# A change to a kernel

A Trainium2 kernel in raw Bass. Each change is traced through the code before it is run; then its result is given, and at the end why.

## The kernel

This version passes the check below.

~~~python
from contextlib import ExitStack
from itertools import combinations
import concourse.bass as bass
from concourse import mybir
F32 = mybir.dt.float32
F16 = mybir.dt.float16
F32R = mybir.dt.float32r
I32 = mybir.dt.int32
ALU = mybir.AluOpType
ACT = mybir.ActivationFunctionType
P = 128
QUAD = 32
PER_GRAM = P // QUAD
N_ONE_HOT = 9
PART_FROM = 3
WARM_UP = (20, 14)
TABLE_RING = 5
TABLE_K = 8
ACT_BLOCK = TABLE_K - 1
ONE_HOT_ROWS = 2048
def plan_tables(vocab):
    least = min(vocab)
    small = [f for f in range(len(vocab)) if vocab[f] == least and least % TABLE_K == 0 and least < ONE_HOT_ROWS]
    def runs_without(one_hot):
        runs = []
        for f in range(len(vocab)):
            if f in one_hot:
                continue
            if runs and runs[-1][-1] == f - 1 and len(runs[-1]) < 4:
                runs[-1].append(f)
            else:
                runs.append([f])
        return runs
    choices = [(*(f for f in fs if f != part), part) for fs in combinations(small, N_ONE_HOT) for part in fs]
    one_hot = min(choices, key=lambda fs: len(runs_without(fs)) + len(runs_without(fs[:-1])))
    return one_hot, runs_without(one_hot[:-1]), runs_without(one_hot)
def dlrm_tower_kernel(nc, bottom, ids, tables, w1, b1, w2, b2, w3, out):
    B, FEAT = ids.shape
    D = bottom.shape[1]
    N1, N2 = w1.shape[1], w2.shape[1]
    CHUNKS = B // P
    COLS = FEAT - 1
    TILES = -(-COLS // PER_GRAM)
    STAGED = TILES // 2
    LONG = COLS % PER_GRAM or PER_GRAM
    FIRST_TILE = [int(r >= LONG) for r in range(PER_GRAM)]
    FREE_ROW = STAGED * PER_GRAM + STAGED * PER_GRAM - LONG
    FREE = QUAD - FREE_ROW
    def place(f):
        t, r = divmod(f - 1, PER_GRAM)
        return r, FIRST_TILE[r] + t
    for f in range(1, FEAT):
        if place(f)[1] < STAGED:
            assert f <= FREE and f + STAGED * PER_GRAM <= FREE_ROW
    assert 2 * STAGED < TILES and COLS < QUAD
    GROUPS = P // PER_GRAM
    GSTEP = 128
    PER_UNIT = 8
    UNITS = GROUPS // PER_UNIT
    GRAM_ROWS = P - QUAD + COLS
    K1 = N1 // P
    PAIR_ROWS = FEAT * (FEAT - 1) // 2
    BANK = 512
    one_hot, *early_late = plan_tables([t.shape[0] for t in tables])
    runs = [early_late[c >= PART_FROM] for c in range(CHUNKS)]
    LAST = CHUNKS - 1
    *most, end_run = runs[LAST]
    runs[LAST] = [*most, end_run[:-1], end_run[-1:]]
    RUNS = [len(runs[c]) for c in range(CHUNKS)]
    LATE_RUNS = [2 * (c == LAST) for c in range(CHUNKS)]
    EARLY_RUNS = min(N_ONE_HOT - 1, RUNS[0])
    slot = {f: i for i, f in enumerate(f for run in runs[0] for f in run)}
    TBL_ROWS = tables[one_hot[0]].shape[0]
    TP = TBL_ROWS // TABLE_K
    TP16 = TP // 16 * 16
    BIAS_ROW = P - 1
    def chunks_of(n):
        return range(PART_FROM if n == N_ONE_HOT - 1 else 0, CHUNKS)
    def samples_of(n):
        return slice(chunks_of(n)[0] * P, B)
    pt_order = [("ids", 0), ("ids", 1)]
    for n in range(N_ONE_HOT):
        pt_order += [("ids", n + 2)] * (n + 2 < N_ONE_HOT) + [(0, n - 1)] * (0 < n <= EARLY_RUNS)
    pt_order += [(c, i) for c in range(CHUNKS) for i in range(RUNS[c]) if (c, i) >= (0, EARLY_RUNS)]
    with ExitStack() as ctx:
        def sb(name, shape, dt=F32):
            return ctx.enter_context(nc.sbuf_tensor(name, shape, dt))
        def ps(name, shape):
            return ctx.enter_context(nc.psum_tensor(name, shape, F32))
        def sem(name):
            return ctx.enter_context(nc.semaphore(name))
        ids_sb = sb("ids_sb", [P, CHUNKS * FEAT], I32)
        ids_h = sb("ids_h", [P, N_ONE_HOT, CHUNKS], F16)
        ids_b = sb("ids_b", [P, 2, B])
        row_i = sb("row_i", [P, TABLE_K], I32)
        row_f = sb("row_f", [P, TABLE_K])
        tbl = sb("tbl", [P, TABLE_RING, TABLE_K, D])
        high = sb("high", [P, 2, TABLE_K, D], F32R)
        low = sb("low", [P, 2, TABLE_K, D], F32R)
        hot = sb("hot", [P, 2, TABLE_K, B], F32R)
        away = sb("away", [P, B])
        rows = sb("rows", [P, 2, len(slot), D])
        ET = sb("ET", [P, CHUNKS, P, QUAD])
        Z = sb("Z", [P, 2, TILES, P])
        W1Z = sb("W1Z", [P, TILES - STAGED, N1])
        W1A = sb("W1A", [P, N1])
        W1B = sb("W1B", [P, N1])
        W1AB = sb("W1AB", [P, N1])
        W2S = sb("W2S", [P, K1, N2])
        W3S = sb("W3S", [P, N2])
        b2_sb = sb("b2_sb", [P, N2])
        ident = sb("ident", [P, P])
        ident_h = sb("ident_h", [P, P], F16)
        ones = sb("ones", [1, P])
        warm = sb("warm", [P, P], F16)
        bot = sb("bot", [P, CHUNKS, D])
        botT = sb("botT", [P, CHUNKS, P])
        H1T = sb("H1T", [P, K1, P])
        H2 = sb("H2", [P, N2])
        prod = sb("prod", [P, N2])
        y = sb("y", [P, CHUNKS])
        pT = [ps(f"pT{i}", [P, BANK]) for i in range(2)]
        pG = [ps(f"pG{i}", [P, PER_UNIT * GSTEP]) for i in range(2)]
        pH = ps("pH", [P, K1 * P])
        pF = ps("pF", [P, N2])
        spare_use = (LAST, RUNS[LAST] - 2)
        pH_last = pT[pt_order.index(spare_use) % 2]
        ids_in = sem("ids_in")
        tbl_in = [sem(f"tbl_in_{n}") for n in range(N_ONE_HOT)]
        bot_in = sem("bot_in")
        w1ab_in = sem("w1ab_in")
        weights_in = sem("weights_in")
        w1z_in = sem("w1z_in")
        rows_in = [[sem(f"rows_in_{c}_{i}") for i in range(RUNS[c])] for c in range(CHUNKS)]
        ident_zero = sem("ident_zero")
        ident_done = sem("ident_done")
        ident_h_done = sem("ident_h_done")
        row_i_done = sem("row_i_done")
        row_f_done = sem("row_f_done")
        ids_h_done = sem("ids_h_done")
        ids_spread = sem("ids_spread")
        ids_b_done = sem("ids_b_done")
        high_done = sem("high_done")
        low_done = sem("low_done")
        hot_done = sem("hot_done")
        away_done = sem("away_done")
        hot_act_done = sem("hot_act_done")
        looked_up = sem("looked_up")
        lookup_moved = sem("lookup_moved")
        pads_done = sem("pads_done")
        w1z_zeroed = sem("w1z_zeroed")
        w1ab_done = sem("w1ab_done")
        bot_transposed = sem("bot_transposed")
        bot_moved = sem("bot_moved")
        transposed = sem("transposed")
        et_act = sem("et_act")
        et_dve = sem("et_dve")
        grams = sem("grams")
        z_act = sem("z_act")
        z_dve = sem("z_dve")
        packed_long = sem("packed_long")
        packed_short = sem("packed_short")
        packed_pool = sem("packed_pool")
        warm_done = sem("warm_done")
        dense1 = sem("dense1")
        z_zeroed = sem("z_zeroed")
        ones_done = sem("ones_done")
        h1_done = sem("h1_done")
        dense2 = sem("dense2")
        h2_done = sem("h2_done")
        y_done = sem("y_done")
        out_done = sem("out_done")
        block = ctx.enter_context(nc.Block())
        def mover(i):
            return (et_dve, et_act)[i % 2]
        def moved_until(c, i):
            return sum(len(range(i % 2, RUNS[b], 2)) for b in range(c)) + i // 2 + 1
        def transposed_until(c, i):
            return sum(RUNS[:c]) + i + 1
        def pack(eng, c, r):
            return eng.dma_start(Z[QUAD * r + FREE_ROW:QUAD * (r + 1), c % 2, STAGED + FIRST_TILE[r]:2 * STAGED, :],
                                 Z[QUAD * r:QUAD * r + FREE, c % 2, FIRST_TILE[r]:STAGED, :])
        @block.sync
        def _(sp):
            sp.dma_start(ids_sb[:, :], ids.rearrange("(p c) f -> p (c f)", c=CHUNKS)).then_inc(ids_in, 16)
            for n, f in enumerate(one_hot):
                if n >= TABLE_RING:
                    sp.wait_ge(low_done, n - TABLE_RING + 1)
                t = tables[f].rearrange("(p k) d -> p k d", k=TABLE_K)
                sp.dma_start(tbl[0:TP16, n % TABLE_RING, :, :], t[0:TP16, :, :]).then_inc(tbl_in[n], 16)
                sp.dma_start(tbl[TP16:TP, n % TABLE_RING, :, :], t[TP16:TP, :, :]).then_inc(tbl_in[n], 16)
                if n == 1:
                    sp.dma_start(bot[:, :, :], bottom.rearrange("(p c) d -> p c d", c=CHUNKS)).then_inc(bot_in, 16)
            sp.dma_start(W1A[:, :], w1[0:D, :]).then_inc(w1ab_in, 16)
            sp.dma_start(W1B[:, :], w1[D + PAIR_ROWS:D + PAIR_ROWS + D, :]).then_inc(w1ab_in, 16)
            sp.wait_ge(w1z_zeroed, TILES - STAGED)
            for f in range(1, FEAT):
                r, t = place(f)
                to, row = (t, QUAD * r + FREE_ROW) if t < STAGED else (t - STAGED, QUAD * r)
                at = D + f * (f - 1) // 2
                sp.dma_start(W1Z[row:row + f, to, :], w1[at:at + f, :]).then_inc(w1z_in, 16)
            sp.dma_start(W1Z[BIAS_ROW:BIAS_ROW + 1, TILES - 1 - STAGED, :], b1.rearrange("(a n) -> a n", a=1)).then_inc(w1z_in, 16)
            sp.dma_start(b2_sb[:, :], b2.rearrange("(a n) -> a n", a=1).to_broadcast([P, N2])).then_inc(weights_in, 16)
            sp.dma_start(W2S[:, :, :], w2.rearrange("(k p) n -> p k n", p=P)).then_inc(weights_in, 16)
            sp.dma_start(W3S[:, :], w3.rearrange("n a -> a n").to_broadcast([P, N2])).then_inc(weights_in, 16)
            for c in range(CHUNKS):
                sp.wait_ge(z_dve, (c + 1) * UNITS)
                sp.wait_ge(z_act, (c + 1) * UNITS)
                for r in range(PER_GRAM - (c == LAST)):
                    pack(sp, c, r).then_inc(packed_long if r < LONG else packed_short, 16)
            sp.wait_ge(y_done, CHUNKS)
            sp.dma_start(out.rearrange("(p c) a -> p (c a)", c=CHUNKS), y[:, :]).then_inc(out_done, 16)
            sp.wait_ge(out_done, 16)
        @block.gpsimd
        def _(pool):
            pool.wait_ge(ident_zero, 1)
            pool.affine_select(out=ident[:, :], in_=ident[:, :], compare_op=ALU.not_equal, fill=1.0,
                               base=0, pattern=[[-1, P]], channel_multiplier=1).then_inc(ident_done, 1)
            pool.iota(row_i[:, :], pattern=[[1, TABLE_K]], base=0, channel_multiplier=TABLE_K).then_inc(row_i_done, 1)
            pool.wait_ge(ids_in, 16)
            for c in range(CHUNKS):
                for i, run in enumerate(runs[c]):
                    if c >= 2:
                        pool.wait_ge(transposed, transposed_until(c - 2, max(
                            j for j, before in enumerate(runs[c - 2]) if set(before) & set(run))))
                    for f in run:
                        pool.indirect_dma_start(
                            out=rows[:, c % 2, slot[f], :], out_offset=None, in_=tables[f][:, :],
                            in_offset=bass.IndirectOffsetOnAxis(ap=ids_sb[:, c * FEAT + f:c * FEAT + f + 1], axis=0),
                        ).then_inc(rows_in[c][i], 16)
            pool.wait_ge(z_dve, CHUNKS * UNITS)
            pool.wait_ge(z_act, CHUNKS * UNITS)
            pack(pool, LAST, PER_GRAM - 1).then_inc(packed_pool, 16)
        def move_run(engine_copy, eng, c, i):
            eng.wait_ge(transposed, transposed_until(c, i))
            f0, n = runs[c][i][0], len(runs[c][i])
            engine_copy(ET[:, c, :, f0:f0 + n].rearrange("d p f -> d f p"),
                        pT[pt_order.index((c, i)) % 2][:, 0:n * P].rearrange("d (f p) -> d f p", p=P)
                        ).then_inc(mover(i), 1)
        def move_gram(engine_copy, eng, c, u, half, moved):
            eng.wait_ge(grams, c * UNITS + u + 1)
            if c >= 2 and u == 0:
                eng.wait_ge(dense1, c - 1)
            src = pG[(c * UNITS + u) % 2][:, :].rearrange("m (j n) -> m j n", n=GSTEP)
            at = u * PER_UNIT * PER_GRAM
            for s in (2 * half, 2 * half + 1):
                for r in range(PER_GRAM):
                    n = len(range(r, COLS, PER_GRAM))
                    last = engine_copy(
                        Z[QUAD * r:QUAD * r + COLS, c % 2, FIRST_TILE[r]:FIRST_TILE[r] + n, at + s:at + PER_UNIT * PER_GRAM:PER_GRAM],
                        src[QUAD * s:QUAD * s + COLS, :, COLS * s + r:COLS * s + COLS:PER_GRAM].rearrange("m j t -> m t j"))
            last.then_inc(moved, 1)
        @block.scalar
        def _(act):
            def ids_and_high(n):
                act.wait_ge(ids_spread, n + 1)
                if n >= 2:
                    act.wait_ge(hot_done, (n - 1) * ACT_BLOCK)
                nc.scalar.copy(ids_b[:, n % 2, samples_of(n)],
                               pT[pt_order.index(("ids", n)) % 2][:, samples_of(n)]).then_inc(ids_b_done, 1)
                act.wait_ge(tbl_in[n], 32)
                if n >= 2:
                    act.wait_ge(looked_up, n - 1)
                nc.scalar.copy(high[0:TP, n % 2, :, :], tbl[0:TP, n % TABLE_RING, :, :]).then_inc(high_done, 1)
            def one_hot_block(n):
                act.wait_ge(ids_b_done, n + 1)
                if n:
                    act.wait_ge(hot_act_done, n)
                else:
                    act.wait_ge(row_f_done, 1)
                nc.scalar.activation(away[0:TP, samples_of(n)], ids_b[0:TP, n % 2, samples_of(n)], ACT.Abs, scale=-1.0,
                                     bias=row_f[0:TP, ACT_BLOCK:ACT_BLOCK + 1]).then_inc(away_done, 1)
                act.wait_ge(away_done, n + 1)
                if n >= 2:
                    act.wait_ge(looked_up, n - 1)
                nc.scalar.activation(hot[0:TP, n % 2, ACT_BLOCK, samples_of(n)], away[0:TP, samples_of(n)],
                                     ACT.Relu, scale=-1.0, bias=1.0).then_inc(hot_act_done, 1)
            def move_lookup(n):
                act.wait_ge(looked_up, n + 1)
                nc.scalar.copy(ET[:, chunks_of(n)[0]:CHUNKS, :, one_hot[n]].rearrange("d c p -> d (c p)"),
                               pG[n % 2][:, samples_of(n)]).then_inc(lookup_moved, 1)
            def zero_pads(c):
                nc.scalar.memzero(ET[:, c, :, FEAT:QUAD]).then_inc(pads_done, 1)
            ids_and_high(0)
            one_hot_block(0)
            for n in range(N_ONE_HOT):
                if n + 1 < N_ONE_HOT:
                    ids_and_high(n + 1)
                    one_hot_block(n + 1)
                if n:
                    move_lookup(n - 1)
                if n >= 2 and (n - 2) % 2 == 1 and n - 2 < EARLY_RUNS:
                    move_run(nc.scalar.copy, act, 0, n - 2)
                for t in range(2 * n, min(2 * n + 2, TILES - STAGED)):
                    nc.scalar.memzero(W1Z[:, t, :]).then_inc(w1z_zeroed, 1)
                if n == 3:
                    zero_pads(0)
            move_lookup(N_ONE_HOT - 1)
            def relu_h1(c):
                act.wait_ge(dense1, c + 1)
                half = K1 // 2
                for k in (0, half):
                    src = pH[:, k * P:(k + half) * P]
                    if c == LAST and k == half:
                        act.wait_ge(dense1, c + 2)
                        src = pH_last[:, 0:half * P]
                    nc.scalar.activation(H1T[:, k:k + half, :].rearrange("n k p -> n (k p)"),
                                         src, ACT.Relu).then_inc(h1_done, 1)
            def runs_of(c, first, end):
                for i in range(first, end):
                    if i % 2 == 1:
                        move_run(nc.scalar.copy, act, c, i)
            runs_of(0, max(N_ONE_HOT - 2, 0), RUNS[0])
            for c in range(CHUNKS):
                if c == 0:
                    act.wait_ge(z_zeroed, 1)
                    act.wait_ge(ones_done, 1)
                for u in range(UNITS):
                    move_gram(nc.scalar.copy, act, c, u, 1, z_act)
                if c + 1 < CHUNKS:
                    zero_pads(c + 1)
                before = RUNS[c + 1] - LATE_RUNS[c + 1] if c < LAST else 0
                runs_of(c + 1, 0, before)
                relu_h1(c)
                if c < LAST:
                    runs_of(c + 1, before, RUNS[c + 1])
        @block.vector
        def _(dve):
            nc.vector.memset(ident[:, :], 0.0).then_inc(ident_zero, 1)
            nc.vector.memset(warm[:, :], 0.0).then_inc(warm_done, 1)
            nc.vector.memset(Z[:, :, :, :], 0.0).then_inc(z_zeroed, 1)
            dve.wait_ge(ident_done, 1)
            nc.vector.tensor_copy(ident_h[:, :], ident[:, :]).then_inc(ident_h_done, 1)
            dve.wait_ge(row_i_done, 1)
            nc.vector.tensor_copy(row_f[:, :], row_i[:, :]).then_inc(row_f_done, 1)
            dve.wait_ge(ids_in, 16)
            ids_cf = ids_sb[:, :].rearrange("p (c f) -> p c f", f=FEAT)
            for n, f in enumerate(one_hot):
                nc.vector.tensor_copy(ids_h[:, n, :], ids_cf[:, :, f]).then_inc(ids_h_done, 1)
            dve.wait_ge(z_zeroed, 1)
            nc.vector.memset(Z[P - QUAD:P, :, TILES - 1, :], 1.0).then_inc(ones_done, 1)
            nc.vector.memset(ones[:, :], 1.0).then_inc(ones_done, 1)
            dve.wait_ge(row_f_done, 1)
            for n in range(N_ONE_HOT):
                dve.wait_ge(ids_b_done, n + 1)
                if n >= 2:
                    dve.wait_ge(looked_up, n - 1)
                for k in range(ACT_BLOCK):
                    if k == TABLE_K // 2:
                        dve.wait_ge(high_done, n + 1)
                        nc.vector.tensor_tensor(low[0:TP, n % 2, :, :], tbl[0:TP, n % TABLE_RING, :, :],
                                                high[0:TP, n % 2, :, :], ALU.subtract).then_inc(low_done, 1)
                    nc.vector.tensor_scalar(hot[0:TP, n % 2, k, samples_of(n)], ids_b[0:TP, n % 2, samples_of(n)],
                                            row_f[0:TP, k:k + 1], None, ALU.is_equal).then_inc(hot_done, 1)
                if n >= 2 and (n - 2) % 2 == 0 and n - 2 < EARLY_RUNS:
                    move_run(nc.vector.tensor_copy, dve, 0, n - 2)
            def dense3(c):
                dve.wait_ge(dense2, c + 1)
                if c == 0:
                    dve.wait_ge(weights_in, 3 * 16)
                if c:
                    dve.wait_ge(y_done, c)
                h2 = pF
                if c < LAST:
                    nc.vector.tensor_tensor(H2[:, :], pF[:, :], b2_sb[:, :], ALU.add).then_inc(h2_done, 1)
                    dve.wait_ge(h2_done, c + 1)
                    h2 = H2
                nc.vector.scalar_tensor_tensor(out=prod[:, :], in0=h2[:, :], scalar=0.0, in1=W3S[:, :],
                                               op0=ALU.max, op1=ALU.mult, accum_out=y[:, c:c + 1]).then_inc(y_done, 1)
            def runs_of(c, first, end):
                for i in range(first, end):
                    if i % 2 == 0:
                        move_run(nc.vector.tensor_copy, dve, c, i)
            runs_of(0, max(N_ONE_HOT - 2, 0), RUNS[0])
            dve.wait_ge(bot_transposed, 1)
            nc.vector.tensor_copy(botT[:, :, :].rearrange("d c p -> d (c p)"), pH[:, :]).then_inc(bot_moved, 1)
            dve.wait_ge(w1ab_in, 32)
            nc.vector.tensor_tensor(W1AB[:, :], W1A[:, :], W1B[:, :], ALU.add).then_inc(w1ab_done, 1)
            for c in range(CHUNKS):
                for u in range(UNITS):
                    move_gram(nc.vector.tensor_copy, dve, c, u, 0, z_dve)
                if c:
                    dense3(c - 1)
                if c + 1 < CHUNKS:
                    runs_of(c + 1, 0, RUNS[c + 1])
            dense3(CHUNKS - 1)
        @block.tensor
        def _(pe):
            def free_pt(use):
                k = pt_order.index(use)
                if k >= 2:
                    before = pt_order[k - 2]
                    if before[0] == "ids":
                        pe.wait_ge(ids_b_done, before[1] + 1)
                    else:
                        pe.wait_ge(mover(before[1]), moved_until(*before))
                return pT[k % 2]
            def spread_ids(n):
                pe.wait_ge(ids_h_done, n + 1)
                bank = free_pt(("ids", n))
                for c in chunks_of(n):
                    last = nc.tensor.matmul(bank[:, c * P:(c + 1) * P], ids_h[:, n, c:c + 1].to_broadcast([P, P]),
                                            ident_h[:, :], start=True, stop=True)
                last.then_inc(ids_spread, 1)
            def transpose_run(c, i):
                pe.wait_ge(rows_in[c][i], 16 * len(runs[c][i]))
                bank = free_pt((c, i))
                for x, f in enumerate(runs[c][i]):
                    last = nc.tensor.transpose(bank[:, x * P:(x + 1) * P], rows[:, c % 2, slot[f], :], ident[:, :])
                last.then_inc(transposed, 1)
            def dense_layer2(c):
                if 0 < c < LAST:
                    pe.wait_ge(h2_done, c)
                for k in range(K1):
                    if k % (K1 // 2) == 0:
                        pe.wait_ge(h1_done, 2 * c + k // (K1 // 2) + 1)
                    last = nc.tensor.matmul(pF[:, :], H1T[:, k, :], W2S[:, k, :],
                                            start=k == 0 and c < LAST, stop=k == K1 - 1)
                last.then_inc(dense2, 1)
            pe.wait_ge(warm_done, 1)
            for x in range(sum(WARM_UP)):
                if x == WARM_UP[0]:
                    pe.wait_ge(ident_h_done, 1)
                    spread_ids(0)
                    spread_ids(1)
                nc.tensor.matmul(pF[:, 0:P], warm[:, :], warm[:, :], start=True, stop=True)
            for n in range(N_ONE_HOT):
                if n == 1:
                    pe.wait_ge(bot_in, 16)
                    for c in range(CHUNKS):
                        last = nc.tensor.transpose(pH[:, c * P:(c + 1) * P], bot[:, c, :], ident[:, :])
                    last.then_inc(bot_transposed, 1)
                if n >= 2:
                    pe.wait_ge(lookup_moved, n - 1)
                half = TABLE_K // 2
                first, second = range(half), range(half, TABLE_K)
                for x, (part, blocks) in enumerate(((high, first), (low, first), (high, second), (low, second))):
                    if x < 2:
                        pe.wait_ge((high_done, low_done)[x], n + 1)
                    for k in blocks:
                        if part is high and k < ACT_BLOCK:
                            pe.wait_ge(hot_done, n * ACT_BLOCK + k + 1)
                        elif part is high:
                            pe.wait_ge(hot_act_done, n + 1)
                        last = nc.tensor.matmul(pG[n % 2][:, samples_of(n)], part[0:TP, n % 2, k, :],
                                                hot[0:TP, n % 2, k, samples_of(n)],
                                                start=x == 0 and k == 0, stop=x == 3 and k == TABLE_K - 1)
                last.then_inc(looked_up, 1)
                if n + 2 < N_ONE_HOT:
                    spread_ids(n + 2)
                if 0 < n <= EARLY_RUNS:
                    transpose_run(0, n - 1)
            for i in range(EARLY_RUNS, RUNS[0]):
                transpose_run(0, i)
            def dense_layer1(c, weights, acts, units=range(K1), first=False, last=False):
                for k in units:
                    bank, at, clears = pH, k, k == 0
                    if c == LAST and k >= K1 // 2:
                        bank, at, clears = pH_last, k - K1 // 2, k == K1 // 2
                    done = nc.tensor.matmul(bank[:, at * P:(at + 1) * P], weights[:, k * P:(k + 1) * P], acts,
                                            start=first and clears, stop=last, skip_group_check=True)
                return done
            def dense_layer1_bottom(c, units=range(K1)):
                if c:
                    pe.wait_ge(h1_done, 2 * c)
                else:
                    pe.wait_ge(bot_moved, 1)
                    pe.wait_ge(w1ab_done, 1)
                if c == LAST and K1 - 1 in units:
                    pe.wait_ge(mover(spare_use[1]), moved_until(*spare_use))
                dense_layer1(c, W1AB, botT[:, c, :], units, first=True)
            for c in range(CHUNKS):
                if c == CHUNKS - 1:
                    dense_layer1_bottom(c, range(K1 // 2))
                pe.wait_ge(pads_done, c + 1)
                for i in range(max(RUNS[c] - 2, 0), RUNS[c]):
                    pe.wait_ge(mover(i), moved_until(c, i))
                for u in range(UNITS):
                    k = c * UNITS + u
                    if k < 2 and c < PART_FROM:
                        pe.wait_ge(lookup_moved, N_ONE_HOT - (k % 2 != (N_ONE_HOT - 1) % 2))
                    elif k == 0:
                        pe.wait_ge(lookup_moved, N_ONE_HOT)
                    if k >= 2:
                        pe.wait_ge(z_dve, k - 1)
                        pe.wait_ge(z_act, k - 1)
                    for j in range(PER_UNIT):
                        s0 = PER_GRAM * (u * PER_UNIT + j)
                        four = ET[:, c, s0:s0 + PER_GRAM, :]
                        last = nc.tensor.matmul(pG[k % 2][0:GRAM_ROWS, j * GSTEP:j * GSTEP + PER_GRAM * COLS],
                                                four.rearrange("d s f -> d (s f)")[:, 0:GRAM_ROWS], four[:, :, 1:FEAT],
                                                start=True, stop=True)
                    last.then_inc(grams, 1)
                early = list(range(RUNS[c + 1] - LATE_RUNS[c + 1])) if c < LAST else []
                def next_run():
                    if early:
                        transpose_run(c + 1, early.pop(0))
                next_run()
                if c:
                    dense_layer2(c - 1)
                if c + 1 < LAST:
                    next_run()
                dense_layer1_bottom(c, range(K1 // 2, K1) if c == LAST else range(K1))
                next_run()
                if c == 0:
                    pe.wait_ge(weights_in, 3 * 16)
                    pe.wait_ge(ones_done, 1)
                    pe.wait_ge(w1z_in, 16 * (COLS + 1))
                pe.wait_ge(z_dve, (c + 1) * UNITS)
                pe.wait_ge(z_act, (c + 1) * UNITS)
                def pairs(t, units=range(K1), last=False):
                    return dense_layer1(c, W1Z[:, t - STAGED, :], Z[:, c % 2, t, :], units, last=last)
                for t in range(2 * STAGED, TILES):
                    pairs(t)
                    next_run()
                if c == 0:
                    next_run()
                if c == LAST:
                    pe.wait_ge(ones_done, 2)
                    pe.wait_ge(h2_done, c)
                    nc.tensor.matmul(pF[:, :], ones[0:1, :], b2_sb[0:1, :], start=True, stop=False)
                pe.wait_ge(packed_long, 16 * LONG * (c + 1))
                pairs(STAGED)
                next_run()
                pe.wait_ge(packed_short, 16 * ((PER_GRAM - LONG) * (c + 1) - (c == LAST)))
                if c == LAST:
                    pe.wait_ge(packed_pool, 16)
                end_tiles = range(STAGED + 1, 2 * STAGED)
                for units in ((range(K1 // 2), range(K1 // 2, K1)) if c == LAST else (range(K1),)):
                    for t in end_tiles:
                        done = pairs(t, units, last=t == end_tiles[-1])
                        if t != end_tiles[-1]:
                            next_run()
                    done.then_inc(dense1, 1)
                if c < LAST:
                    for i in range(RUNS[c + 1] - LATE_RUNS[c + 1], RUNS[c + 1]):
                        transpose_run(c + 1, i)
            dense_layer2(LAST)
def kernel(**inputs):
    import numpy as np
    import concourse.bacc as bacc
    from concourse.bass_utils import run_bass_kernel_spmd
    n_tables = sum(name.startswith("tbl_") for name in inputs)
    names = ["r_bottom_mlp_out", "ids"] + [f"tbl_{i}" for i in range(n_tables)] + ["W_top1", "b_top1", "W_top2", "b_top2", "W_top3"]
    nc = bacc.Bacc("TRN2", target_bir_lowering=False, num_devices=1)
    arrays, aps = {}, {}
    for name in names:
        a = np.ascontiguousarray(inputs[name])
        arrays[f"in_{name}"] = a
        aps[name] = nc.dram_tensor(f"in_{name}", a.shape, mybir.dt.from_np(a.dtype), kind="ExternalInput").ap()
    out = nc.dram_tensor("out_y", (inputs["ids"].shape[0], 1), F32, kind="ExternalOutput").ap()
    dlrm_tower_kernel(nc, aps["r_bottom_mlp_out"], aps["ids"], [aps[f"tbl_{i}"] for i in range(n_tables)],
                      aps["W_top1"], aps["b_top1"], aps["W_top2"], aps["b_top2"], aps["W_top3"], out)
    r = run_bass_kernel_spmd(nc, [arrays], core_ids=[0])
    return r.results[0]["out_y"]
~~~

## The check

Each version is built for the chip and then run in the instruction-level simulator with its race detector on. The run must end, and the outputs must be finite and agree with the reference within bounds. A version can fail by a data race, a semaphore race, a deadlock, NaN or inf, wrong values, a read of memory that it has not written, or a refusal by the build. The simulator fills memory that was never written with NaN and refuses most reads of bytes that still belong to an earlier tile.

## Change 1, to the kernel above

~~~diff
--- before.py
+++ after.py
@@ -12,7 +12,7 @@
 QUAD = 32
 PER_GRAM = P // QUAD
 N_ONE_HOT = 9
-PART_FROM = 3
+PART_FROM = 2
 WARM_UP = (20, 14)
 TABLE_RING = 5
 TABLE_K = 8
@@ -68,7 +68,8 @@
     runs[LAST] = [*most, end_run[:-1], end_run[-1:]]
     RUNS = [len(runs[c]) for c in range(CHUNKS)]
     LATE_RUNS = [2 * (c == LAST) for c in range(CHUNKS)]
-    EARLY_RUNS = min(N_ONE_HOT - 1, RUNS[0])
+    EARLY_RUNS = min(N_ONE_HOT - 2, RUNS[0])
+    DVE_LATER = max(N_ONE_HOT - 5, 0)
     slot = {f: i for i, f in enumerate(f for run in runs[0] for f in run)}
     TBL_ROWS = tables[one_hot[0]].shape[0]
     TP = TBL_ROWS // TABLE_K
@@ -79,7 +80,7 @@
     def samples_of(n):
         return slice(chunks_of(n)[0] * P, B)
     pt_order = [("ids", 0), ("ids", 1)]
-    for n in range(N_ONE_HOT):
+    for n in range(N_ONE_HOT - 1):
         pt_order += [("ids", n + 2)] * (n + 2 < N_ONE_HOT) + [(0, n - 1)] * (0 < n <= EARLY_RUNS)
     pt_order += [(c, i) for c in range(CHUNKS) for i in range(RUNS[c]) if (c, i) >= (0, EARLY_RUNS)]
     with ExitStack() as ctx:
@@ -122,7 +123,9 @@
         pT = [ps(f"pT{i}", [P, BANK]) for i in range(2)]
         pG = [ps(f"pG{i}", [P, PER_UNIT * GSTEP]) for i in range(2)]
         pH = ps("pH", [P, K1 * P])
-        pF = ps("pF", [P, N2])
+        pF = ps("pF", [P, BANK])
+        h2_psum = pF[:, 0:N2]
+        looked_up_psum = [pG[n % 2] for n in range(N_ONE_HOT - 1)] + [pF]
         spare_use = (LAST, RUNS[LAST] - 2)
         pH_last = pT[pt_order.index(spare_use) % 2]
         ids_in = sem("ids_in")
@@ -206,7 +209,7 @@
             for c in range(CHUNKS):
                 sp.wait_ge(z_dve, (c + 1) * UNITS)
                 sp.wait_ge(z_act, (c + 1) * UNITS)
-                for r in range(PER_GRAM - (c == LAST)):
+                for r in [r for r in range(PER_GRAM) if (c, r) != (LAST, LONG - 1)]:
                     pack(sp, c, r).then_inc(packed_long if r < LONG else packed_short, 16)
             sp.wait_ge(y_done, CHUNKS)
             sp.dma_start(out.rearrange("(p c) a -> p (c a)", c=CHUNKS), y[:, :]).then_inc(out_done, 16)
@@ -230,7 +233,7 @@
                         ).then_inc(rows_in[c][i], 16)
             pool.wait_ge(z_dve, CHUNKS * UNITS)
             pool.wait_ge(z_act, CHUNKS * UNITS)
-            pack(pool, LAST, PER_GRAM - 1).then_inc(packed_pool, 16)
+            pack(pool, LAST, LONG - 1).then_inc(packed_pool, 16)
         def move_run(engine_copy, eng, c, i):
             eng.wait_ge(transposed, transposed_until(c, i))
             f0, n = runs[c][i][0], len(runs[c][i])
@@ -247,7 +250,8 @@
                 for r in range(PER_GRAM):
                     n = len(range(r, COLS, PER_GRAM))
                     last = engine_copy(
-                        Z[QUAD * r:QUAD * r + COLS, c % 2, FIRST_TILE[r]:FIRST_TILE[r] + n, at + s:at + PER_UNIT * PER_GRAM:PER_GRAM],
+                        Z[QUAD * r:QUAD * r + COLS, c % 2, FIRST_TILE[r]:FIRST_TILE[r] + n,
+                          at + s:at + PER_UNIT * PER_GRAM:PER_GRAM],
                         src[QUAD * s:QUAD * s + COLS, :, COLS * s + r:COLS * s + COLS:PER_GRAM].rearrange("m j t -> m t j"))
             last.then_inc(moved, 1)
         @block.scalar
@@ -278,7 +282,7 @@
             def move_lookup(n):
                 act.wait_ge(looked_up, n + 1)
                 nc.scalar.copy(ET[:, chunks_of(n)[0]:CHUNKS, :, one_hot[n]].rearrange("d c p -> d (c p)"),
-                               pG[n % 2][:, samples_of(n)]).then_inc(lookup_moved, 1)
+                               looked_up_psum[n][:, samples_of(n)]).then_inc(lookup_moved, 1)
             def zero_pads(c):
                 nc.scalar.memzero(ET[:, c, :, FEAT:QUAD]).then_inc(pads_done, 1)
             ids_and_high(0)
@@ -295,7 +299,6 @@
                     nc.scalar.memzero(W1Z[:, t, :]).then_inc(w1z_zeroed, 1)
                 if n == 3:
                     zero_pads(0)
-            move_lookup(N_ONE_HOT - 1)
             def relu_h1(c):
                 act.wait_ge(dense1, c + 1)
                 half = K1 // 2
@@ -310,13 +313,15 @@
                 for i in range(first, end):
                     if i % 2 == 1:
                         move_run(nc.scalar.copy, act, c, i)
-            runs_of(0, max(N_ONE_HOT - 2, 0), RUNS[0])
+            runs_of(0, N_ONE_HOT - 2, RUNS[0])
             for c in range(CHUNKS):
                 if c == 0:
                     act.wait_ge(z_zeroed, 1)
                     act.wait_ge(ones_done, 1)
                 for u in range(UNITS):
                     move_gram(nc.scalar.copy, act, c, u, 1, z_act)
+                if c == 0:
+                    move_lookup(N_ONE_HOT - 1)
                 if c + 1 < CHUNKS:
                     zero_pads(c + 1)
                 before = RUNS[c + 1] - LATE_RUNS[c + 1] if c < LAST else 0
@@ -341,7 +346,7 @@
             nc.vector.memset(Z[P - QUAD:P, :, TILES - 1, :], 1.0).then_inc(ones_done, 1)
             nc.vector.memset(ones[:, :], 1.0).then_inc(ones_done, 1)
             dve.wait_ge(row_f_done, 1)
-            for n in range(N_ONE_HOT):
+            def one_hot_and_low(n):
                 dve.wait_ge(ids_b_done, n + 1)
                 if n >= 2:
                     dve.wait_ge(looked_up, n - 1)
@@ -352,7 +357,9 @@
                                                 high[0:TP, n % 2, :, :], ALU.subtract).then_inc(low_done, 1)
                     nc.vector.tensor_scalar(hot[0:TP, n % 2, k, samples_of(n)], ids_b[0:TP, n % 2, samples_of(n)],
                                             row_f[0:TP, k:k + 1], None, ALU.is_equal).then_inc(hot_done, 1)
-                if n >= 2 and (n - 2) % 2 == 0 and n - 2 < EARLY_RUNS:
+            for n in range(N_ONE_HOT - 1):
+                one_hot_and_low(n)
+                if n >= 2 and (n - 2) % 2 == 0 and n - 2 < min(EARLY_RUNS, DVE_LATER):
                     move_run(nc.vector.tensor_copy, dve, 0, n - 2)
             def dense3(c):
                 dve.wait_ge(dense2, c + 1)
@@ -360,22 +367,23 @@
                     dve.wait_ge(weights_in, 3 * 16)
                 if c:
                     dve.wait_ge(y_done, c)
-                h2 = pF
+                h2 = h2_psum
                 if c < LAST:
-                    nc.vector.tensor_tensor(H2[:, :], pF[:, :], b2_sb[:, :], ALU.add).then_inc(h2_done, 1)
+                    nc.vector.tensor_tensor(H2[:, :], h2_psum, b2_sb[:, :], ALU.add).then_inc(h2_done, 1)
                     dve.wait_ge(h2_done, c + 1)
-                    h2 = H2
-                nc.vector.scalar_tensor_tensor(out=prod[:, :], in0=h2[:, :], scalar=0.0, in1=W3S[:, :],
+                    h2 = H2[:, :]
+                nc.vector.scalar_tensor_tensor(out=prod[:, :], in0=h2, scalar=0.0, in1=W3S[:, :],
                                                op0=ALU.max, op1=ALU.mult, accum_out=y[:, c:c + 1]).then_inc(y_done, 1)
             def runs_of(c, first, end):
                 for i in range(first, end):
                     if i % 2 == 0:
                         move_run(nc.vector.tensor_copy, dve, c, i)
-            runs_of(0, max(N_ONE_HOT - 2, 0), RUNS[0])
+            runs_of(0, DVE_LATER, RUNS[0])
             dve.wait_ge(bot_transposed, 1)
             nc.vector.tensor_copy(botT[:, :, :].rearrange("d c p -> d (c p)"), pH[:, :]).then_inc(bot_moved, 1)
             dve.wait_ge(w1ab_in, 32)
             nc.vector.tensor_tensor(W1AB[:, :], W1A[:, :], W1B[:, :], ALU.add).then_inc(w1ab_done, 1)
+            one_hot_and_low(N_ONE_HOT - 1)
             for c in range(CHUNKS):
                 for u in range(UNITS):
                     move_gram(nc.vector.tensor_copy, dve, c, u, 0, z_dve)
@@ -409,12 +417,14 @@
                     last = nc.tensor.transpose(bank[:, x * P:(x + 1) * P], rows[:, c % 2, slot[f], :], ident[:, :])
                 last.then_inc(transposed, 1)
             def dense_layer2(c):
-                if 0 < c < LAST:
+                if c == 0:
+                    pe.wait_ge(lookup_moved, N_ONE_HOT)
+                elif c < LAST:
                     pe.wait_ge(h2_done, c)
                 for k in range(K1):
                     if k % (K1 // 2) == 0:
                         pe.wait_ge(h1_done, 2 * c + k // (K1 // 2) + 1)
-                    last = nc.tensor.matmul(pF[:, :], H1T[:, k, :], W2S[:, k, :],
+                    last = nc.tensor.matmul(h2_psum, H1T[:, k, :], W2S[:, k, :],
                                             start=k == 0 and c < LAST, stop=k == K1 - 1)
                 last.then_inc(dense2, 1)
             pe.wait_ge(warm_done, 1)
@@ -424,14 +434,7 @@
                     spread_ids(0)
                     spread_ids(1)
                 nc.tensor.matmul(pF[:, 0:P], warm[:, :], warm[:, :], start=True, stop=True)
-            for n in range(N_ONE_HOT):
-                if n == 1:
-                    pe.wait_ge(bot_in, 16)
-                    for c in range(CHUNKS):
-                        last = nc.tensor.transpose(pH[:, c * P:(c + 1) * P], bot[:, c, :], ident[:, :])
-                    last.then_inc(bot_transposed, 1)
-                if n >= 2:
-                    pe.wait_ge(lookup_moved, n - 1)
+            def look_up(n):
                 half = TABLE_K // 2
                 first, second = range(half), range(half, TABLE_K)
                 for x, (part, blocks) in enumerate(((high, first), (low, first), (high, second), (low, second))):
@@ -442,10 +445,19 @@
                             pe.wait_ge(hot_done, n * ACT_BLOCK + k + 1)
                         elif part is high:
                             pe.wait_ge(hot_act_done, n + 1)
-                        last = nc.tensor.matmul(pG[n % 2][:, samples_of(n)], part[0:TP, n % 2, k, :],
+                        last = nc.tensor.matmul(looked_up_psum[n][:, samples_of(n)], part[0:TP, n % 2, k, :],
                                                 hot[0:TP, n % 2, k, samples_of(n)],
                                                 start=x == 0 and k == 0, stop=x == 3 and k == TABLE_K - 1)
                 last.then_inc(looked_up, 1)
+            for n in range(N_ONE_HOT - 1):
+                if n == 1:
+                    pe.wait_ge(bot_in, 16)
+                    for c in range(CHUNKS):
+                        last = nc.tensor.transpose(pH[:, c * P:(c + 1) * P], bot[:, c, :], ident[:, :])
+                    last.then_inc(bot_transposed, 1)
+                if n >= 2:
+                    pe.wait_ge(lookup_moved, n - 1)
+                look_up(n)
                 if n + 2 < N_ONE_HOT:
                     spread_ids(n + 2)
                 if 0 < n <= EARLY_RUNS:
@@ -477,10 +489,8 @@
                     pe.wait_ge(mover(i), moved_until(c, i))
                 for u in range(UNITS):
                     k = c * UNITS + u
-                    if k < 2 and c < PART_FROM:
-                        pe.wait_ge(lookup_moved, N_ONE_HOT - (k % 2 != (N_ONE_HOT - 1) % 2))
-                    elif k == 0:
-                        pe.wait_ge(lookup_moved, N_ONE_HOT)
+                    if k == 0:
+                        pe.wait_ge(lookup_moved, N_ONE_HOT - 1)
                     if k >= 2:
                         pe.wait_ge(z_dve, k - 1)
                         pe.wait_ge(z_act, k - 1)
@@ -515,16 +525,17 @@
                     next_run()
                 if c == 0:
                     next_run()
+                    look_up(N_ONE_HOT - 1)
                 if c == LAST:
                     pe.wait_ge(ones_done, 2)
                     pe.wait_ge(h2_done, c)
-                    nc.tensor.matmul(pF[:, :], ones[0:1, :], b2_sb[0:1, :], start=True, stop=False)
-                pe.wait_ge(packed_long, 16 * LONG * (c + 1))
+                    nc.tensor.matmul(h2_psum, ones[0:1, :], b2_sb[0:1, :], start=True, stop=False)
+                pe.wait_ge(packed_long, 16 * (LONG * (c + 1) - (c == LAST)))
+                if c == LAST:
+                    pe.wait_ge(packed_pool, 16)
                 pairs(STAGED)
                 next_run()
-                pe.wait_ge(packed_short, 16 * ((PER_GRAM - LONG) * (c + 1) - (c == LAST)))
-                if c == LAST:
-                    pe.wait_ge(packed_pool, 16)
+                pe.wait_ge(packed_short, 16 * (PER_GRAM - LONG) * (c + 1))
                 end_tiles = range(STAGED + 1, 2 * STAGED)
                 for units in ((range(K1 // 2), range(K1 // 2, K1)) if c == LAST else (range(K1),)):
                     for t in end_tiles:
~~~

### Trace

1. The diff, hunk by hunk.
- `PART_FROM` goes 3 to 2: this alters `chunks_of(8)`, `samples_of(8)` and `runs[2]`.
- `EARLY_RUNS` is capped at 7, and `DVE_LATER` = 4 is new.
- `pt_order` is built over n = 0..7.
- `pF` grows to [P, 512]; `h2_psum` and `looked_up_psum` are new, and lookup 8 now targets `pF`.
- On SP and Pool, the last chunk's pack given to Pool changes from r = 3 to r = LONG-1.
- The `Z[...]` line in `move_gram` is only wrapped.
- ACT: `move_lookup` reads `looked_up_psum[n]`. `move_lookup(8)` moves from before the gram copies to after chunk 0's gram copies. The start of `runs_of` stays 7.
- DVE: the table body becomes `one_hot_and_low`, and table 8 moves after `W1AB`. Early runs from 4 up move after the loop. `dense3` uses `h2_psum`.
- PE: `look_up` becomes a function, and `look_up(8)` moves into c == 0 after the first `pairs` loop and its `next_run()`. `dense_layer2(0)` waits `lookup_moved`. The gram guard becomes `lookup_moved >= 8`. The packed waits change.

2. Sizes. `B` fits one bank because `bank[:, c * P:(c + 1) * P]` lives in a 512-column tensor. The old `PART_FROM = 3` with `chunks_of(8)[0]` needs a chunk 3. So CHUNKS = 4, LAST = 3. `UNITS` = 32/8 = 4. The shapes of `ids` are not printed; 26 tables is the usual DLRM count and fits the asserts: COLS = 25, TILES = 7, STAGED = 3, LONG = 1. In any case `assert 2 * STAGED < TILES` gives at least one trip of `for t in range(2 * STAGED, TILES)`.

3. PSUM space: `pT` 2 x 2 KiB, `pG` 2 x 4 KiB, `pH` 2 KiB with K1 = 4 (its copy into `botT` needs K1 = CHUNKS), `pF` now 2 KiB. The sum is 16384 bytes, exactly the 16 KiB per partition in the Trainium skill's PSUM page. It fits.

4. Does `PART_FROM = 2` break the run lists? `runs[2]` and `runs[3]` start as one list, but `runs[LAST] = [*most, ...]` rebinds and does not mutate. Slots come from `runs[0]`, a superset. Pool at c = 2 looks for overlaps of late runs with `runs[0]`, and each has one. Feature `one_hot[-1]` is gathered for chunks 0, 1 and comes from lookup 8 for chunks 2, 3. Nothing is lost.

5. Does `pt_order` match PE's issue? The order is ids0, ids1, ids2, ids3, (0,0), ids4, (0,1), ids5, (0,2), ids6, (0,3), ids7, (0,4), ids8, (0,5), (0,6), then the rest. PE issues `look_up(n)`, `spread_ids(n + 2)`, `transpose_run(0, n - 1)` for n up to 7: the same sequence.

6. Can the delayed DVE moves stall the early loop? (0,5) at index 14 needs (0,4), which DVE moves only after `one_hot_and_low(7)`. That body needs `ids_b_done` 8, `looked_up` 6 and `high_done` 8. ACT gives the last in iteration 6, needing `ids_spread` 8 and `looked_up` 6, both issued by PE before (0,5). ACT iteration 7 needs `ids_spread` 9 and `looked_up` 7, which also precede (0,5). Each wait points backwards, so this part runs. DVE moves 0, 2 in the loop and 4, 6, ... in `runs_of(0, DVE_LATER, ...)`, each once and in order.

7. Are table 8's operands ready at the new place? DVE waits `ids_b_done` 9, `looked_up` 7, `high_done` 9. ACT wrote `high` slot 0 and `hot[..., 7]` after `looked_up` 7. DVE reaches `one_hot_and_low(8)` after `bot_transposed` and `w1ab_in`, neither of which depends on it. `low_done` 9 and `hot_done` 63 follow.

8. Gram start: k = 0 waits `lookup_moved` 8, so both `pG` tensors are drained by moves 6 and 7. ACT reaches those before its gram copies. Chunk 0's `ET` does not need lookup 8. Good.

9. Where does ACT stand after chunk 0's gram copies? The code is:
`if c == 0: move_lookup(N_ONE_HOT - 1)`, then `zero_pads(c + 1)`, then `runs_of(c + 1, 0, before)`.
`move_lookup(8)` begins with `act.wait_ge(looked_up, 9)`. Until that value arrives, ACT moves none of chunk 1's odd runs. `et_act` stays at the number of odd runs of chunk 0; for example 3 if RUNS[0] = 7.

10. What does PE do before it raises `looked_up` to 9? For c = 0, after the four gram units:
- `next_run()` issues (1,0).
- `if c + 1 < LAST: next_run()`, 1 < 3, issues (1,1).
- `dense_layer1_bottom(0)`, then `next_run()` issues (1,2).
- The `pairs(t)` loop, at least one trip (t = 6), has `next_run()`: (1,3).
- `if c == 0: next_run()` issues (1,4), and only then `look_up(N_ONE_HOT - 1)`.
Each `transpose_run` calls `free_pt`. For chunk 1 the entries are adjacent in `pt_order`, so (1,2) needs (1,0) and (1,3) needs (1,1).

11. Can (1,2) pass? It waits `et_dve` for (1,0). DVE finishes its gram halves, then `runs_of(1, ...)` moves (1,0). That passes.

12. Can (1,3) pass? `before` = (1,1), `mover(1)` = `et_act`, and the value is `moved_until(1, 1)` = odd runs of chunk 0 plus 1; 4 in the example. ACT makes that increment only in `runs_of(1, ...)`, behind `move_lookup(8)`. That waits for `looked_up` 9, which PE increments behind (1,3). PE's waits and ACT's waits are in program order, so neither can skip ahead. The cycle is PE (1,3) -> ACT move of (1,1) -> ACT `move_lookup(8)` -> PE `look_up(8)` -> PE (1,3).

13. Does (1,3) exist? `early` holds all RUNS[1] runs, since `LATE_RUNS[1]` = 0. Chunk 1 gathers all features but eight: 18 for 26 tables, in runs of at most 4, so at least 5 runs. The cycle exists independent of timing.

14. Remaining places. `look_up(8)` writes `pF[:, 256:512]` with start, and `dense_layer2(0)` waits `lookup_moved` 9 before clearing the bank. The last chunk's packs: `packed_long` 16 * (LONG * 4 - 1) plus `packed_pool` covers tile STAGED, and `packed_short` covers the rest. `h2_psum` passed as an access pattern keeps the old columns. No fault in these.

15. Weighing. Data placement and bank ownership of the moved lookup look sound, but step 12's cycle holds on every schedule once chunk 1 has four runs. No earlier race appears. The forecast is that the run stops in chunk 0, with PE waiting on `et_act` and ACT on `looked_up`. The only unprinted fact it leans on is the number of tables.

Verdict before the run: it deadlocks (chance of passing: 4 in 100).

### Result

The version deadlocked.

~~~text
DeadlockException: Deadlock detected!
simulate(): machine quiescent with 33 timeline(s) still parked — deadlock:
  core 0 I-116: parked on SemWait { wait: SyncWait { sync_type: semaphore, id: 164, ant_name: Some("z_dve"), wait_mode: sem_ge_imm, wait_value: Some(8), wait_reg: None }, receive_overhead_ns: 0 }
  core 0 I-1420: parked on SemWait { wait: SyncWait { sync_type: semaphore, id: 160, ant_name: Some("et_act"), wait_mode: sem_ge_imm, wait_value: Some(4), wait_reg: None }, receive_overhead_ns: 29 }
  core 0 I-346: parked on SemWait { wait: SyncWait { sync_type: semaphore, id: 159, ant_name: Some("transposed"), wait_mode: sem_ge_imm, wait_value: Some(10), wait_reg: None }, receive_overhead_ns: 8 }
  core 0 I-551: parked on SemWait { wait: SyncWait { sync_type: semaphore, id: 152, ant_name: Some("looked_up"), wait_mode: sem_ge_imm, wait_value: Some(9), wait_reg: None }, receive_overhead_ns: 8 }
[cut]
~~~

## Trying a fix

Step 12 found it: I-1420 is PE in `free_pt` for (1,3), parked on `et_act` 4 because `moved_until(1, 1)` is 4; I-551 is ACT in `move_lookup(8)`, parked on `looked_up` 9. ACT must move chunk 1's runs before that wait.

~~~diff
--- before.py
+++ after.py
@@ -321,10 +321,10 @@
                 for u in range(UNITS):
                     move_gram(nc.scalar.copy, act, c, u, 1, z_act)
-                if c == 0:
-                    move_lookup(N_ONE_HOT - 1)
                 if c + 1 < CHUNKS:
                     zero_pads(c + 1)
                 before = RUNS[c + 1] - LATE_RUNS[c + 1] if c < LAST else 0
                 runs_of(c + 1, 0, before)
+                if c == 0:
+                    move_lookup(N_ONE_HOT - 1)
                 relu_h1(c)
                 if c < LAST:
~~~

ACT now frees the banks for (1,3) and later runs before it waits for `looked_up` 9. PE transposes chunk 1's runs without `lookup_moved` 9, which it first needs in `dense_layer2(0)`, after chunk 1's grams. ACT raises it before `relu_h1(0)`, so no wait points back. `pF` and chunks 2 and 3 of `ET` stay guarded. The risk is a race in the moved lookup or packs that the deadlock hid; passing is likely. Chance of passing: 88 in 100.

The patched version passed the check.

The pass confirms that the cycle is gone and that no hidden fault showed; the patched version was not run on a chip. It cures the fault. "ACT must move chunk 1's runs before that wait" is too strong: moving (1,1) is enough, or `look_up(8)` could precede (1,3) on PE. The patch holds lookup 8's move behind (1,5), which PE transposes only after `look_up(8)`.

## Why change 1 failed

The rule comes from the code: each engine's program issues its waits in order, so nothing behind an unmet wait can satisfy another engine. Before the change, PE issued `look_up(8)` ahead of every chunk 1 run, so ACT's wait for it withheld no bank. The Trainium skill's hang page lists unsatisfiable semaphore waits as a cause of hangs, so a chip would hang too (not run).

The trace in hindsight. Step 12 decided it, with the order listed in step 10. Step 5 is false where it ends the early order with "(0,5), (0,6)". With PE stopped at (1,3), `transposed` stands at RUNS[0] + 3, and a parked wait for 10 together with three odd runs gives RUNS[0] = 6. `EARLY_RUNS` is therefore 6 and (0,6) does not exist; the orders still match. Step 9's example of "RUNS[0] = 7" gives the same 3 odd runs. Steps 2 and 13 rested on a guessed table count. The result settles that (1,3) exists and is waited for.

To carry over. When a PE result, or another engine's wait for it, is moved within its program, list what that other engine still owes PE behind the wait, and check that PE needs none of it before producing the result, bank-freeing moves in a two-bank ring included.
